# Normalised large-kernel convolution with generated middle taps, 1x1 fusion and residual

A Trainium2 kernel in raw Bass, and a series of changes to it. Each change is traced through the code, then its result is given.

The kernel takes 16 images of 64 by 192 by 192, group-normalises them, convolves 16 channels with a 13 by 13 kernel whose middle taps carry a 3 by 3 part generated per image, fuses all channels with one matrix product and adds the input back. ACT, DVE and PE each walk an `image` body of six steps, two row groups per step, with steps 1 to 3 in a `Fori`. PE accumulates three convolution parts and the fusion in PSUM from fp16 high and low halves; ACT normalises, evacuates and makes high halves; DVE makes low halves, statistics, residuals and the small chain that prepares the next image. The SP and Pool queues load the input and the attention rows. Semaphores order all of it: in the image loop a wait's count is computed from the group, the piece, the step s or the image b, and `prep_dve` counts 35 links per image.

## The inputs

The reference program's inputs, by name, type and shape:

~~~text
x: float32 [16, 64, 192, 192]
L0_conv_w1: float32 [8, 16]
L0_conv_b1: float32 [8]
L0_conv_w2: float32 [144, 8]
L0_conv_b2: float32 [144]
L0_conv_lk_filter: float32 [16, 16, 13, 13]
L0_conv_fusion_w: float32 [64, 64]
L0_conv_fusion_b: float32 [64]
~~~

## The kernel

This version passes the check below. Parts that the changes do not touch are left out, as marked.

~~~python
from contextlib import ExitStack
import concourse.bass as bass
from concourse import mybir
F32 = mybir.dt.float32
F16 = mybir.dt.float16
ALU = mybir.AluOpType
ACT = mybir.ActivationFunctionType
AX = mybir.AxisListType
B, C, H, W = 16, 64, 192, 192
ATT = 16
IDT = C - ATT
HID = 8
LK, SK = 13, 3
PH, PW = 4, 2
NQ = H // PH
BY, BM = 4, 4
T = 12
TS = T // 2
P4 = NQ // T
P8 = 2 * P4
NW = W // 4
MW = NW + 1
PIX = P4 * 2 * W
HALF = 2 * W
R = 16
ZROWS = NQ + 1
ZS = 64.0
WS = 1024.0
WF = 48.0
TINY = 1e-30
MID = [(by, m) for by in (1, 2) for m in (0, 1)]
BLOCKS = MID + [(by, m) for by in range(BY) for m in range(-1, BM - 1) if (by, m) not in MID]
NM, NB = len(MID), len(BLOCKS)
NS = NB - NM
NPOS = PH * PW
NT = SK * SK
GN_EPS = 1e-5
EDGE = 6
CHAIN = 35
SCALES_AT = 11
MIDS_AT = 24
_C = {}
# ... lines 43 to 47 left out
NCONST = _at
def build(nc, x, wbase, consts, tap, out):
    with ExitStack() as ctx:
        def sb(name, shape, dt=F32):
            return ctx.enter_context(nc.sbuf_tensor(name, shape, dt))
        def ps(name, shape):
            return ctx.enter_context(nc.psum_tensor(name, shape, F32))
        def sem(name):
            return ctx.enter_context(nc.semaphore(name))
# ... lines 57 to 152 left out
        mid_high = sem("mid_high")
        mid_ready = sem("mid_ready")
        a_high = sem("a_high")
        a_ready = sem("a_ready")
        apart = sem("apart")
        block = ctx.enter_context(nc.Block())
        def c(name):
            a, n = _C[name]
            return cst[:, a:a + n]
        def mid(e):
            n = NM * NPOS
            return m_sum[:, :] if e == 2 else w_mid[:, e * n:(e + 1) * n, :].rearrange("p n m -> p (n m)")
        def same(e):
            return (s_sum if e == 2 else s_base[:, e:e + 1, :]).rearrange("p s n -> p (s n)")
        def place(f, j, e):
            on, oyl = j // 2, j % 2
            return f[96:128, :].rearrange("p (a l n o) -> p a l n o", a=P4, l=2, o=4)[:, :, oyl, :, 2 * on + e]
# ... lines 170 to 172 left out
        def images(eng, image):
            image(eng, 0, 0, True, False)
            with eng.Fori(0, (B - 2) // 2) as i:
                image(eng, 2 * i + 1, 1, False, False)
                image(eng, 2 * i + 2, 0, False, False)
            image(eng, B - 1, (B - 1) % 2, False, True)
        def wait_apart(eng, waited, count):
            eng.wait_ge(waited, count)
            eng.sem_inc(apart, 1)
        def parts_of_x():
            for k in range(2):
                yield k, slice(48 * k, 48 * k + 48), slice(ATT, C)
                yield k, slice(96 + 16 * k, 112 + 16 * k), slice(0, ATT)
        @block.sync
        def _(sp):
            def load_x(b, t, slot, landed, before=None):
                if before is not None:
                    wait_apart(sp, landed, before)
                for k, part, ch in parts_of_x():
                    sp.dma_start(xr[part, bass.ds(slot, 1), :].rearrange("c s (p n) -> c (s p) n", p=P4),
                                 x_v[bass.ds(b, 1), k, ch, bass.ds(P4 * t, P4), :].rearrange("b c p n -> (b c) p n")
                                 ).then_inc(landed, 16)
            def store(b, t, slot, m):
                wait_apart(sp, out_ready, m + 1)
                for k, part, ch in parts_of_x():
                    sp.dma_start(out_v[bass.ds(b, 1), k, ch, bass.ds(P4 * t, P4), :].rearrange("b c p n -> (b c) p n"),
                                 xr[part, bass.ds(slot, 1), :].rearrange("c s (p n) -> c (s p) n", p=P4)
                                 ).then_inc(x_store, 16)
                wait_apart(sp, x_store, 64 * (m + 1))
            for m in range(T):
                load_x(0, m, m, x_first[m % 4], 64 * (m // 4) if m >= 4 else None)
            for k in range(R - T):
                if k == 1:
                    sp.wait_ge(same_ready, 3)
                load_x(1, k, T + k, x_load[k % 2], 64 * (k // 2) if k >= 2 else None)
            with sp.Fori(0, B - 2) as b:
                with sp.Fori(0, 4) as g:
# ... lines 210 to 228 left out
        def z_parts(t):
            both = [(0, 64), (64, 128)]
            if isinstance(t, int) and t == 0:
                return [(0, 1, 0, [(32, 64), (96, 128)]), (1, 5, 1, both)]
            if isinstance(t, int) and t == T - 1:
                return [(46, 2, 0, both), (48, 1, 2, [(0, 32), (64, 96)])]
            return [(P4 * t + 2, P4, 0, both)]
        def z_wide_parts(t):
            return [(q0, n, r0, [(0, 128)] if parts[0] == (0, 64) else parts) for q0, n, r0, parts in z_parts(t)]
        SETUP = 14
        @block.gpsimd
        def _(pool):
            def load_att(b, t, par, s):
                if s is not None:
                    pool.wait_ge(z_norm, s - 1)
                for ix in range(PW):
                    for h in range(2):
                        if isinstance(t, int) and t == 0:
                            p0, n, r0 = 0, 5 + h, 1 - h
                        elif isinstance(t, int) and t == T - 1:
                            p0, n, r0 = 45 + h, 3 - h, 0
                        else:
                            p0, n, r0 = P4 * t + 1 + h, P4, 0
                        at = 64 * ix + 32 * h
# ... lines 253 to 260 left out
            def largest(b):
                wait_apart(pool, prep_dve, CHAIN * b + 19)
                nc.gpsimd.partition_all_reduce(wmax[:, :], kmax[:, :], 128,
                                               bass.bass_isa.ReduceOp.max).then_inc(max_ready, 1)
            def image(eng, b, par, first, last):
                with eng.Fori(1, T // 2 - 1) as j:
                    for u in range(2):
                        load_att(b, 2 * j + u, u, b * T + 2 * j + u)
                for t in (T - 2, T - 1):
                    load_att(b, t, t % 2, b * T + t)
                if not last:
                    for t in (0, 1):
                        load_att(b + 1, t, t, (b + 1) * T + t)
                    largest(b + 1)
# ... lines 275 to 277 left out
        def _(act):
# ... lines 279 to 282 left out
            act.dma_start(taps[:, :, :], tap.rearrange("p (n t) -> p n t", t=NT)).then_inc(const_load, 16)
            def evacuate(g, par):
                act.wait_ge(fuse_done, g + 1)
                nc.scalar.activation(fus[:, :, 0:HALF], fus[:, :, 0:HALF], ACT.Identity,
                                     bias=c("fb"), scale=unscale[:, par:par + 1]).then_inc(fused_ready, 1)
            def identity_part(g, par):
                for h in range(P4):
                    if not (isinstance(g, int) and g == 0):
                        act.wait_ge(f_split, P4 * g + h - 3)
                    src = xr[0:96, bass.ds(g % R, 1), h * HALF:(h + 1) * HALF].rearrange("p s n -> p (s n)")
                    nc.scalar.activation(f_z[:, h, :], src, ACT.Identity,
                                         bias=shf[0:96, par, 0:1], scale=scl[0:96, par, 0:1]).then_inc(f_norm, 1)
            def conv_part(g, h, s, e):
                act.wait_ge((even_ready, odd_ready)[e], s + 1)
                if h == 0 and e == 0 and not (isinstance(g, int) and g == 0):
                    act.wait_ge(fuse_done, g - 1)
                y = (y_even, y_odd)[e]
                for j in range(4):
                    last = nc.scalar.activation(place(f_hi[:, h, :], j, e), y[32 * j:32 * j + 32, P4 * h:P4 * h + P4, :], ACT.Copy)
                last.then_inc(f_conv, 1)
            def move_a(s, par):
                act.wait_ge(conv_done[0], s + 1)
                if not (isinstance(s, int) and s == 0):
                    act.wait_ge(f_ready, 2 * s)
                a = conv[:, 0, 0:P8 * MW].rearrange("p (a n) -> p a n", a=P8)
                nc.scalar.activation(y_odd[0:64, :, :], a[64:128, :, 0:NW], ACT.Copy, scale=cscale[64:128, par:par + 1])
                nc.scalar.activation(y_odd[64:128, :, :], a[0:64, :, 1:MW], ACT.Copy,
                                     scale=cscale[0:64, par:par + 1]).then_inc(a_moved, 1)
            def copy_b(s, par):
                act.wait_ge(conv_done[1], s + 1)
                nc.scalar.activation(y_even[:, :, :], conv[:, 1, 0:P8 * NW].rearrange("p (a n) -> p a n", a=P8), ACT.Copy,
                                     scale=cscale[:, par:par + 1]).then_inc(b_copied, 1)
            def z_piece(t, par, ipar, s):
                act.wait_ge(att_load[par], 128 * ((s - par) // 2 + 1) if isinstance(s, int) else (s - par) * 64 + 128)
                if not (isinstance(s, int) and s == 0):
                    act.wait_ge(z_ready, s)
                for q0, n, r0, parts in z_parts(t):
                    for a, b in parts:
                        j0 = 2 if a < 64 else 0
                        last = nc.scalar.activation(z_f[a:b, r0:r0 + n, j0:j0 + W], raw[a:b, par, r0:r0 + n, :], ACT.Identity,
                                                    bias=shf[a:b, ipar, 1:2], scale=scl[a:b, ipar, 1:2])
                last.then_inc(z_norm, 1)
                act.wait_ge(z_norm, s + 1)
                for q0, n, r0, parts in z_wide_parts(t):
                    for a, b in parts:
                        for e in range(2):
                            nc.scalar.activation(z_hi[a:b, e, bass.ds(q0, n), :], z_f[a:b, r0:r0 + n, e:4 * MW:4], ACT.Copy)
                act.wait_ge(z_added, s + 1)
                for q0, n, r0, parts in z_wide_parts(t):
                    for a, b in parts:
                        last = nc.scalar.activation(z_hi[a:b, 2, bass.ds(q0, n), :], z_sum[a:b, r0:r0 + n, :], ACT.Copy)
                last.then_inc(z_high, 1)
            def prep_root(b):
                act.wait_ge(prep_dve, CHAIN * b + 4)
                nc.scalar.activation(root[:, :], vg[:, :], ACT.Sqrt).then_inc(root_ready, 1)
            def prep_hidden(b):
                act.wait_ge(prep_dve, CHAIN * b + 14)
                nc.scalar.activation(hid[:, :], hpre[:, :], ACT.Gelu).then_inc(hid_ready, 1)
            def high_of(b, e, s):
                act.wait_ge(prep_dve, CHAIN * b + MIDS_AT)
                if s is not None:
                    act.wait_ge(conv_done[e], s)
                nc.scalar.activation(w_hi[:, e, 0:NM, :].rearrange("p k m -> p (k m)"), mid(e), ACT.Copy,
                                     scale=wscale[:, 0:1]).then_inc(mid_high, 1)
            def high_of_fusion(b, par):
                act.wait_ge(prep_dve, CHAIN * b + CHAIN)
                nc.scalar.activation(a_hi[:, par, :], c("fw"), ACT.Copy, scale=avec[:, 0:1]).then_inc(a_high, 1)
            def image(eng, b, par, first, last):
                def step(t):
                    s = b * TS + t
                    at = t if isinstance(t, int) else None
                    old = 1 - par if at == 0 else par
                    begin = first and at == 0
                    ahead = at == TS - 1 and not last
                    if not begin:
                        conv_part(2 * s - 2, 0, s - 1, 1)
                        conv_part(2 * s - 1, 1, s - 1, 0)
                        conv_part(2 * s - 1, 1, s - 1, 1)
                    if at == 0 and not first:
                        high_of(b, 2, s)
                        high_of_fusion(b, par)
                    if at != TS - 1:
                        z_piece(2 * t + 2, 0, par, 2 * s + 2)
                    if not begin:
                        evacuate(2 * s - 2, old)
                    identity_part(2 * s, par)
                    if ahead:
                        prep_root(b + 1)
                    move_a(s, par)
                    if at != TS - 1:
                        z_piece(2 * t + 3, 1, par, 2 * s + 3)
                    elif not last:
                        act.wait_ge(prep_dve, CHAIN * (b + 1) + SCALES_AT)
                        z_piece(0, 0, 1 - par, 2 * s + 2)
                        z_piece(1, 1, 1 - par, 2 * s + 3)
                        copy_b(s, par)
                        prep_hidden(b + 1)
                    identity_part(2 * s + 1, par)
                    if not begin:
                        evacuate(2 * s - 1, old)
                    if not ahead:
                        copy_b(s, par)
                    else:
                        high_of(b + 1, 0, s + 1)
                        high_of(b + 1, 1, s + 1)
                    conv_part(2 * s, 0, s, 0)
                step(0)
                with eng.Fori(1, TS - 2) as t:
                    step(t)
                step(TS - 2)
                step(TS - 1)
            for e in range(3):
                act.wait_ge(setup_chain, SETUP + (7 if e == 2 else 6))
                nc.scalar.activation(w_hi[:, e, NM:NB, :].rearrange("p k m -> p (k m)"), same(e), ACT.Copy,
                                     scale=wscale[:, 0:1]).then_inc(same_high, 1)
            act.wait_ge(zeroed, 9)
            prep_root(0)
            act.wait_ge(prep_dve, SCALES_AT)
            for k in range(2):
                z_piece(k, k, 0, k)
            prep_hidden(0)
            for e in range(3):
                high_of(0, e, None)
            high_of_fusion(0, 0)
            images(act, image)
            steps, lpar = B * TS, (B - 1) % 2
            conv_part(2 * steps - 2, 0, steps - 1, 1)
            conv_part(2 * steps - 1, 1, steps - 1, 0)
            conv_part(2 * steps - 1, 1, steps - 1, 1)
            evacuate(2 * steps - 2, lpar)
            evacuate(2 * steps - 1, lpar)
        @block.vector
        def _(dve):
            def residual(g):
                dve.wait_ge(fused_ready, g + 1)
                dst = xr[:, bass.ds(g % R, 1), :].rearrange("p s (a n) -> p (s a) n", a=P4)
                nc.vector.tensor_tensor(dst, dst, fus[:, :, 0:HALF], ALU.add).then_inc(out_ready, 1)
            def identity_split(g, k):
                if not (isinstance(g, int) and g < 2):
                    dve.wait_ge(fuse_done, g - 1)
                for h in range(P4 + 1):
                    if h < P4:
                        dve.wait_ge(f_norm, P4 * g + h + 1)
                        nc.vector.tensor_copy(f_hi[0:96, k, h * HALF:(h + 1) * HALF], f_z[:, h, :]).then_inc(f_cast, 1)
                    if h > 0:
                        at = slice((h - 1) * HALF, h * HALF)
                        dve.wait_ge(f_cast, P4 * g + h)
                        nc.vector.tensor_tensor(f_lo[0:96, k, at], f_z[:, h - 1, :], f_hi[0:96, k, at],
                                                ALU.subtract).then_inc(f_split, 1)
            def conv_low(g, h, e):
                dve.wait_ge(f_conv, 2 * g + e + 1)
                y = (y_even, y_odd)[e]
                for j in range(4):
                    last = nc.vector.tensor_tensor(place(f_lo[:, h, :], j, e), y[32 * j:32 * j + 32, P4 * h:P4 * h + P4, :],
                                                   place(f_hi[:, h, :], j, e), ALU.subtract)
                if e == 1:
                    last.then_inc(f_ready, 1)
            def even_columns(s, par):
                dve.wait_ge(a_moved, s + 1)
                dve.wait_ge(b_copied, s + 1)
                nc.vector.tensor_tensor(y_odd[:, :, :], y_odd[:, :, :], y_even[:, :, :], ALU.add).then_inc(ab_ready, 1)
                dve.wait_ge(ab_ready, s + 1)
                a = conv[:, 0, 0:P8 * MW].rearrange("p (a n) -> p a n", a=P8)[:, :, 0:NW]
                nc.vector.scalar_tensor_tensor(out=y_even[:, :, :], in0=a, scalar=cscale[:, par:par + 1], in1=y_even[:, :, :],
                                               op0=ALU.mult, op1=ALU.add).then_inc(even_ready, 1)
            def odd_columns(s, par):
                dve.wait_ge(conv_done[2], s + 1)
                dve.wait_ge(even_ready, s + 1)
                nc.vector.scalar_tensor_tensor(out=y_odd[:, :, :], in0=conv[:, 2, 0:P8 * NW].rearrange("p (a n) -> p a n", a=P8),
                                               scalar=cscale[:, par:par + 1], in1=y_odd[:, :, :],
                                               op0=ALU.mult, op1=ALU.subtract).then_inc(odd_ready, 1)
            def z_split(t, s):
                dve.wait_ge(z_norm, s + 1)
                for q0, n, r0, parts in z_wide_parts(t):
                    for a, b in parts:
                        last = nc.vector.tensor_tensor(z_sum[a:b, r0:r0 + n, :], z_f[a:b, r0:r0 + n, 1:4 * MW:4],
                                                       z_f[a:b, r0:r0 + n, 2:4 * MW:4], ALU.add)
                last.then_inc(z_added, 1)
                dve.wait_ge(z_high, s + 1)
                dve.wait_ge(z_added, s + 1)
                for q0, n, r0, parts in z_wide_parts(t):
                    for a, b in parts:
                        rows = bass.ds(q0, n)
                        for e in range(2):
                            nc.vector.tensor_tensor(z_lo[a:b, e, rows, :], z_f[a:b, r0:r0 + n, e:4 * MW:4],
                                                    z_hi[a:b, e, rows, :], ALU.subtract)
                        last = nc.vector.tensor_tensor(z_lo[a:b, 2, rows, :], z_sum[a:b, r0:r0 + n, :],
                                                       z_hi[a:b, 2, rows, :], ALU.subtract)
                last.then_inc(z_ready, 1)
            def statistics(t, m, landed, count):
                dve.wait_ge(landed, count)
                for n in range(3):
                    nc.vector.bn_stats(stats[:, bass.ds(3 * t + n, 1), :].rearrange("p s n -> p (s n)"),
                                       xr[:, bass.ds(m % R, 1), 512 * n:512 * n + 512].rearrange("p s n -> p (s n)")
                                       ).then_inc(stat_done, 1)
            linked = [0]
            def link_of(b, first):
                linked[0] = first
                def link(ins):
                    ins.then_inc(prep_dve, 1)
                    linked[0] += 1
                    dve.wait_ge(prep_dve, CHAIN * b + linked[0])
                return link
            def prepare_mean(b):
                link = link_of(b, 0)
                wait_apart(dve, stat_done, 3 * T * b + 3 * T)
                link(nc.vector.bn_aggr(st[:, 0:2], stats[:, :, :].rearrange("p s n -> p (s n)")))
            def prepare_variance(b):
                link = link_of(b, 1)
                dve.wait_ge(group_mean, b + 1)
                link(nc.vector.tensor_tensor(st[:, 2:3], st[:, 0:1], small[:, 0:1], ALU.subtract))
                link(nc.vector.scalar_tensor_tensor(out=st[:, 3:4], in0=st[:, 2:3], scalar=st[:, 2:3], in1=st[:, 1:2],
                                                    op0=ALU.mult, op1=ALU.add))
                dve.wait_ge(group_stats, b + 1)
                link(nc.vector.tensor_scalar(vg[:, :], small[:, 7:12:4], GN_EPS, None, ALU.add))
            def prepare_scales(b, par):
                link = link_of(b, 4)
                dve.wait_ge(root_ready, b + 1)
                link(nc.vector.reciprocal(rstd[:, :], root[:, :]))
                link(nc.vector.tensor_tensor(newt[:, :], rstd[:, :], rstd[:, :], ALU.mult))
                link(nc.vector.tensor_tensor(newt[:, :], newt[:, :], vg[:, :], ALU.mult))
                link(nc.vector.tensor_scalar(newt[:, :], newt[:, :], -0.5, 1.5, ALU.mult, ALU.add))
                link(nc.vector.tensor_tensor(rstd[:, :], rstd[:, :], newt[:, :], ALU.mult))
                link(nc.vector.tensor_scalar(scl[:, par, :], rstd[:, :], ZS, None, ALU.mult))
                link(nc.vector.scalar_tensor_tensor(out=shf[:, par, :], in0=small[:, 4:9:4], scalar=-1.0, in1=scl[:, par, :],
                                                    op0=ALU.mult, op1=ALU.mult))
                link(nc.vector.tensor_tensor(pooled[:, :], small[:, 14:15], rstd[:, 1:2], ALU.mult))
                link(nc.vector.tensor_scalar(pw1[:, :], c("w1"), pooled[:, 0:1], None, ALU.mult))
            def prepare_kernel(b):
                link = link_of(b, 13)
                dve.wait_ge(hidden_pre, b + 1)
                link(nc.vector.tensor_tensor(hpre[:, :], small[:, 16:16 + HID], c("b1"), ALU.add))
                dve.wait_ge(hid_ready, b + 1)
                link(nc.vector.tensor_tensor(kprod[:, :, :], c("w2").rearrange("p (t j) -> p t j", j=HID),
                                             hid[:, :].rearrange("p (o j) -> p o j", o=1).to_broadcast([128, NT, HID]), ALU.mult))
                link(nc.vector.tensor_reduce(kern[:, :], kprod[:, :, :], AX.X, ALU.add))
                link(nc.vector.tensor_tensor(kern[:, :], kern[:, :], c("b2"), ALU.add))
                link(nc.vector.tensor_reduce(kmax[:, :], kern[:, :], AX.X, ALU.max, apply_absolute_value=True))
                link(nc.vector.tensor_tensor(kmax[:, :], kmax[:, :], lkmax[:, :], ALU.max))
                link(nc.vector.tensor_tensor(vprod[:, :, :], taps[:, :, :],
                                             kern[:, :].rearrange("p (o t) -> p o t", o=1).to_broadcast([128, 2 * NM * NPOS, NT]),
                                             ALU.mult))
                link(nc.vector.tensor_reduce(vtap[:, :], vprod[:, :, :], AX.X, ALU.add))
                link(nc.vector.tensor_tensor(w_mid[:, :, :],
                                             vtap[:, :].rearrange("p (n o) -> p n o", o=1).to_broadcast([128, 2 * NM * NPOS, ATT]),
                                             c("delta").rearrange("p (o m) -> p o m", o=1).to_broadcast([128, 2 * NM * NPOS, ATT]), ALU.mult))
                link(nc.vector.tensor_tensor(w_mid[:, :, :], w_mid[:, :, :],
                                             m_base[:, :, :, :].rearrange("p e k (n m) -> p (e k n) m", m=ATT), ALU.add))
                link(nc.vector.tensor_tensor(m_sum[:, :], mid(0), mid(1), ALU.add))
            def prepare_results(b, par):
                link = link_of(b, MIDS_AT)
                dve.wait_ge(max_ready, b + 1)
                link(nc.vector.tensor_scalar(wsafe[:, :], wmax[:, :], TINY, None, ALU.max))
                link(nc.vector.tensor_scalar(avec[:, :], wsafe[:, :], c("rows")[:, 0:1], c("rows")[:, 1:2], ALU.mult, ALU.add))
                link(nc.vector.scalar_tensor_tensor(out=fscale[:, 0:1], in0=wsafe[:, :], scalar=magmax[:, 1:2], in1=magmax[:, 0:1],
                                                    op0=ALU.mult, op1=ALU.max))
                link(nc.vector.tensor_scalar(fscale[:, 0:1], fscale[:, 0:1], TINY, None, ALU.max))
                link(nc.vector.reciprocal(fscale[:, 1:2], fscale[:, 0:1]))
                link(nc.vector.tensor_scalar(fscale[:, 1:2], fscale[:, 1:2], WS, None, ALU.mult))
                link(nc.vector.tensor_tensor(avec[:, :], avec[:, :], fscale[:, 1:2], ALU.mult))
                link(nc.vector.tensor_scalar(unscale[:, par:par + 1], fscale[:, 0:1], 1.0 / WS, None, ALU.mult))
                link(nc.vector.tensor_tensor(wsafe[:, :], wsafe[:, :], wscale[:, :], ALU.mult))
                link(nc.vector.reciprocal(wsafe[:, :], wsafe[:, :]))
                link(nc.vector.tensor_scalar(cscale[:, par:par + 1], wsafe[:, :], 1.0 / ZS, None, ALU.mult))
            def low_of(b, e):
                dve.wait_ge(mid_high, 3 * b + e + 1)
                nc.vector.scalar_tensor_tensor(out=w_lo[:, e, 0:NM, :].rearrange("p k m -> p (k m)"),
                                               in0=mid(e), scalar=wscale[:, 0:1],
                                               in1=w_hi[:, e, 0:NM, :].rearrange("p k m -> p (k m)"),
                                               op0=ALU.mult, op1=ALU.subtract).then_inc(mid_ready, 1)
            def low_of_fusion(b, par):
                dve.wait_ge(a_high, b + 1)
                nc.vector.scalar_tensor_tensor(out=a_lo[:, par, :], in0=c("fw"), scalar=avec[:, 0:1], in1=a_hi[:, par, :],
                                               op0=ALU.mult, op1=ALU.subtract).then_inc(a_ready, 1)
            def image(eng, b, par, first, last):
                def stat(t):
                    odd = (t if isinstance(t, int) else stat_odd[0]) % 2
                    count = 64 * (6 * b + (t - odd) // 2 + 1) if isinstance(t, int) else 64 * (6 * b + 1) + 32 * (t - odd)
                    statistics(t, (b + 1) * T + t, x_load[odd], count)
                stat_odd = [0]
                def step(t):
                    s = b * TS + t
                    at = t if isinstance(t, int) else None
                    begin = first and at == 0
                    ahead = at == TS - 1 and not last
                    if not begin:
                        conv_low(2 * s - 2, 0, 1)
                        if at == 0:
                            identity_split(2 * s - 1, 1)
                        conv_low(2 * s - 1, 1, 0)
                        conv_low(2 * s - 1, 1, 1)
                    if at == 0 and not first:
                        low_of(b, 2)
                        low_of_fusion(b, par)
                    if ahead:
                        stat(2 * t + 1)
                        prepare_mean(b + 1)
                    if at != TS - 1:
                        z_split(2 * t + 2, 2 * s + 2)
                    if not begin:
                        residual(2 * s - 2)
                    if not last and at != TS - 1:
                        stat_odd[0] = 0
                        stat(2 * t)
                    if ahead:
                        prepare_variance(b + 1)
                        prepare_scales(b + 1, 1 - par)
                    identity_split(2 * s, 0)
                    if ahead:
                        z_split(0, 2 * s + 2)
                        z_split(1, 2 * s + 3)
                        even_columns(s, par)
                        prepare_kernel(b + 1)
                    else:
                        if at != TS - 1:
                            z_split(2 * t + 3, 2 * s + 3)
                        if not last:
                            stat_odd[0] = 1
                            stat(2 * t + 1)
                    if not begin:
                        residual(2 * s - 1)
                    if not ahead:
                        even_columns(s, par)
                    if ahead:
                        low_of(b + 1, 0)
                        low_of(b + 1, 1)
                        prepare_results(b + 1, 1 - par)
                    else:
                        if at == TS - 2 and not last:
                            stat(T - 2)
                        identity_split(2 * s + 1, 1)
                    conv_low(2 * s, 0, 0)
                    odd_columns(s, par)
                step(0)
                with eng.Fori(1, TS - 2) as t:
                    step(t)
                step(TS - 2)
                step(TS - 1)
            nc.vector.memset(z_f[:, :, :], 0.0).then_inc(zeroed, 1)
            for q, h in ((0, 0), (ZROWS - 1, 1)):
                for ix in range(PW):
                    for z in (z_hi, z_lo):
                        at = 64 * ix + 32 * h
                        nc.vector.memset(z[at:at + 32, :, q, :], 0.0).then_inc(zeroed, 1)
            for t in range(2):
                statistics(t, t, x_first[t % 4], 64 * (t // 4 + 1))
            count = [0]
            def setup(ins):
                ins.then_inc(setup_chain, 1)
                count[0] += 1
                dve.wait_ge(setup_chain, count[0])
            def magnitude(out_, in_):
                setup(nc.vector.scalar_tensor_tensor(out=out_, in0=in_, scalar=-1.0, in1=in_, op0=ALU.mult, op1=ALU.max))
            dve.wait_ge(const_load, 32)
            magnitude(abs1[:, :], c("w1"))
            magnitude(absb[:, :], c("b1"))
            magnitude(abs2[:, :], c("w2"))
            magnitude(absb2[:, :], c("b2"))
            setup(nc.vector.tensor_reduce(frow[:, :], c("fw"), AX.X, ALU.max, apply_absolute_value=True))
            setup(nc.vector.tensor_tensor(mags[:, 0:1], frow[:, :], c("rows")[:, 1:2], ALU.mult))
            setup(nc.vector.tensor_tensor(mags[:, 1:2], frow[:, :], c("rows")[:, 0:1], ALU.mult))
            dve.wait_ge(bound_sum, 1)
            setup(nc.vector.tensor_tensor(hpre[:, :], absb[:, :], small[:, 16:16 + HID], ALU.add))
            setup(nc.vector.tensor_tensor(kprod[:, :, :], abs2[:, :].rearrange("p (t j) -> p t j", j=HID),
                                          hpre[:, :].rearrange("p (o j) -> p o j", o=1).to_broadcast([128, NT, HID]), ALU.mult))
            setup(nc.vector.tensor_reduce(kern[:, :], kprod[:, :, :], AX.X, ALU.add))
            setup(nc.vector.tensor_tensor(kern[:, :], kern[:, :], absb2[:, :], ALU.add))
# ... lines 650 to 671 left out
            for t in range(6, T):
                statistics(t, t, x_first[t % 4], 64 * (t // 4 + 1))
            prepare_mean(0)
            prepare_variance(0)
            prepare_scales(0, 0)
            for k in range(2):
                z_split(k, k)
            prepare_kernel(0)
            for e in range(3):
                low_of(0, e)
            prepare_results(0, 0)
            low_of_fusion(0, 0)
            images(dve, image)
            steps = B * TS
            conv_low(2 * steps - 2, 0, 1)
            conv_low(2 * steps - 1, 1, 0)
            conv_low(2 * steps - 1, 1, 1)
            residual(2 * steps - 2)
            residual(2 * steps - 1)
        @block.tensor
        def _(pe):
            def group_means(b):
                pe.wait_ge(prep_dve, CHAIN * b + 1)
                nc.tensor.matmul(small[:, 0:1], c("gx"), st[:, 0:1], start=True, stop=True).then_inc(group_mean, 1)
            def group_all(b):
                pe.wait_ge(prep_dve, CHAIN * b + 3)
                for n, m in enumerate(("gx", "ga", "ca")):
                    last = nc.tensor.matmul(small[:, 4 + 4 * n:8 + 4 * n], c(m), st[:, :], start=True, stop=True)
                last.then_inc(group_stats, 1)
            def generator(b):
                pe.wait_ge(prep_dve, CHAIN * b + 13)
                nc.tensor.matmul(small[:, 16:16 + HID], c("ones"), pw1[:, :], start=True, stop=True).then_inc(hidden_pre, 1)
            def convolve(e, t, s, between):
                at = t if isinstance(t, int) else None
                wide = MW if e == 0 else NW
                out = conv[:, e, 0:P8 * wide].rearrange("p (a n) -> p a n", a=P8)
                whole = (0, 0) if at == TS - 1 else (BY - 1, 0)
                order = [BLOCKS.index(whole)] + [k for k in range(NM, NB) if BLOCKS[k] != whole] + list(range(NM))
                for i, k in enumerate(order):
                    if i in between:
                        between[i]()
                    by, m = BLOCKS[k]
                    n0, n1 = max(0, -m), min(wide, MW - m)
                    a0 = 1 if by == 0 and at == 0 else 0
                    a1 = P8 - 1 if by == BY - 1 and at == TS - 1 else P8
                    rows = bass.ds(P8 * t + by - 1 + a0, a1 - a0)
                    for n, (w, z) in enumerate(((w_hi, z_hi), (w_hi, z_lo), (w_lo, z_hi))):
                        last = nc.tensor.matmul(out[:, a0:a1, n0:n1], w[:, e, k, :], z[:, e, rows, n0 + m:n1 + m],
                                                start=(i == 0 and n == 0), stop=(i == NB - 1 and n == 2))
                last.then_inc(conv_done[e], 1)
            def fuse(g, k, par):
                pe.wait_ge(f_ready, g + 1)
                if not (isinstance(g, int) and g == 0):
                    pe.wait_ge(out_ready, g)
                for a in range(P4):
                    for n, (w, f) in enumerate(((a_hi, f_hi), (a_hi, f_lo), (a_lo, f_hi))):
                        last = nc.tensor.matmul(fus[:, a, 0:HALF], w[:, par, :], f[:, k, a * HALF:(a + 1) * HALF],
                                                start=(n == 0), stop=(n == 2))
                last.then_inc(fuse_done, 1)
            def image(eng, b, par, first, last):
                def step(t):
                    s = b * TS + t
                    at = t if isinstance(t, int) else None
                    old = 1 - par if at == 0 else par
                    in_a, in_b, in_c = {}, {}, {}
                    if not (first and at == 0):
                        in_a[13] = lambda: fuse(2 * s - 2, 0, old)
                        in_b[13] = lambda: fuse(2 * s - 1, 1, old)
                    if at == TS - 1 and not last:
                        in_b[0] = lambda: group_means(b + 1)
                        in_b[4] = lambda: group_all(b + 1)
                        in_b[11] = lambda: generator(b + 1)
                    if at == 0:
                        in_a[NS] = lambda: wait_apart(pe, mid_ready, 3 * b + 1)
                        in_b[NS] = lambda: wait_apart(pe, mid_ready, 3 * b + 2)
                        in_c[NS] = lambda: wait_apart(pe, mid_ready, 3 * b + 3)
                    pe.wait_ge(z_ready, 2 * s + 2)
                    if not (first and at == 0):
                        pe.wait_ge(even_ready, s)
                    convolve(0, t, s, in_a)
                    if not (first and at == 0):
                        pe.wait_ge(b_copied, s)
                    convolve(1, t, s, in_b)
                    if not (first and at == 0):
                        pe.wait_ge(odd_ready, s)
                    convolve(2, t, s, in_c)
                    if at == 0:
                        wait_apart(pe, a_ready, b + 1)
                step(0)
                with eng.Fori(1, TS - 2) as t:
                    step(t)
                step(TS - 2)
                step(TS - 1)
            pe.wait_ge(setup_chain, 1)
            nc.tensor.matmul(small[:, 16:16 + HID], c("ones"), abs1[:, :], start=True, stop=True).then_inc(bound_sum, 1)
            group_means(0)
            group_all(0)
            generator(0)
            pe.wait_ge(same_ready, 3)
            images(pe, image)
            fuse(B * T - 2, 0, (B - 1) % 2)
            fuse(B * T - 1, 1, (B - 1) % 2)
def layouts(x, w1, b1, w2, b2, lk, fw, fb):
    import numpy as np
    ix, iy, ci = np.meshgrid(np.arange(PW), np.arange(PH), np.arange(ATT), indexing="ij")
    ix, iy, ci = ix.ravel(), iy.ravel(), ci.ravel()
    ox, oyl, oyh, co = np.meshgrid(np.arange(PW), np.arange(2), np.arange(2), np.arange(ATT), indexing="ij")
    ox, oy, co = ox.ravel(), (2 * oyh + oyl).ravel(), co.ravel()
    wbase = np.zeros((128, 2, NB, 128), lk.dtype)
    tap = np.zeros((128, 2, NM, NPOS, NT), np.float16)
    for e in range(2):
        for k, (by, m) in enumerate(BLOCKS):
            ky = PH * by + iy[:, None] - oy[None, :]
            kx = 2 * (2 * m + ix[:, None] - ox[None, :] + 2) + e
            ok = (ky >= 0) & (ky < LK) & (kx >= 0) & (kx < LK)
            p, o = np.nonzero(ok)
            wbase[p, e, k, o] = lk[co[o], ci[p], ky[p, o], kx[p, o]]
            ty, tx = ky - (LK - SK) // 2, kx - (LK - SK) // 2
            ok = (ty >= 0) & (ty < SK) & (tx >= 0) & (tx < SK)
            if k < NM:
                p, o = np.nonzero(ok[:, ::ATT])
                tap[p, e, k, o, (SK * ty + tx)[:, ::ATT][p, o]] = 1.0
            else:
                assert not ok.any()
    kk = np.concatenate([np.repeat([0, 1], IDT), np.repeat([0, 1], ATT)])
    cc = np.concatenate([np.tile(np.arange(ATT, C), 2), np.tile(np.arange(ATT), 2)])
# ... lines 798 to 819 left out
def kernel(**inputs):
# ... lines 821 to 827 left out
    args = [nc.dram_tensor(n, a.shape, mybir.dt.from_np(a.dtype), kind="ExternalInput").ap() for n, a in arrays.items()]
    out = nc.dram_tensor("out", (B, C, H, W), F32, kind="ExternalOutput").ap()
# ... lines 830 to 833 left out
~~~

## The check

Each version is built for the chip and then run in the instruction-level simulator with its race detector on. The run must end, and the outputs must be finite and agree with the reference within bounds. A version can fail by a data race (a PSUM bank conflict among them), a semaphore race, a deadlock, NaN or inf, wrong values, a read of memory that it has not written, or a refusal by the build. The simulator fills memory that was never written with NaN and refuses most reads of bytes that still belong to an earlier tile.

## Change 1, to the kernel above

~~~diff
--- before.py
+++ after.py
@@ -363,29 +363,26 @@
                         high_of_fusion(b, par)
                     if at != TS - 1:
                         z_piece(2 * t + 2, 0, par, 2 * s + 2)
+                    identity_part(2 * s, par)
                     if not begin:
                         evacuate(2 * s - 2, old)
-                    identity_part(2 * s, par)
-                    if ahead:
-                        prep_root(b + 1)
                     move_a(s, par)
                     if at != TS - 1:
                         z_piece(2 * t + 3, 1, par, 2 * s + 3)
                     elif not last:
+                        prep_root(b + 1)
                         act.wait_ge(prep_dve, CHAIN * (b + 1) + SCALES_AT)
                         z_piece(0, 0, 1 - par, 2 * s + 2)
-                        z_piece(1, 1, 1 - par, 2 * s + 3)
-                        copy_b(s, par)
                         prep_hidden(b + 1)
                     identity_part(2 * s + 1, par)
-                    if not begin:
-                        evacuate(2 * s - 1, old)
-                    if not ahead:
-                        copy_b(s, par)
-                    else:
+                    copy_b(s, par)
+                    if ahead:
+                        z_piece(1, 1, 1 - par, 2 * s + 3)
                         high_of(b + 1, 0, s + 1)
                         high_of(b + 1, 1, s + 1)
                     conv_part(2 * s, 0, s, 0)
+                    if not begin:
+                        evacuate(2 * s - 1, old)
                 step(0)
                 with eng.Fori(1, TS - 2) as t:
                     step(t)
@@ -567,51 +564,45 @@
                     ahead = at == TS - 1 and not last
                     if not begin:
                         conv_low(2 * s - 2, 0, 1)
-                        if at == 0:
-                            identity_split(2 * s - 1, 1)
                         conv_low(2 * s - 1, 1, 0)
                         conv_low(2 * s - 1, 1, 1)
                     if at == 0 and not first:
                         low_of(b, 2)
                         low_of_fusion(b, par)
                     if ahead:
+                        stat(T - 1)
+                        prepare_mean(b + 1)
+                    elif not last:
+                        if at == 0:
+                            stat(0)
+                        stat_odd[0] = 1
                         stat(2 * t + 1)
-                        prepare_mean(b + 1)
                     if at != TS - 1:
                         z_split(2 * t + 2, 2 * s + 2)
                     if not begin:
                         residual(2 * s - 2)
-                    if not last and at != TS - 1:
-                        stat_odd[0] = 0
-                        stat(2 * t)
+                    identity_split(2 * s, 0)
                     if ahead:
                         prepare_variance(b + 1)
                         prepare_scales(b + 1, 1 - par)
-                    identity_split(2 * s, 0)
-                    if ahead:
                         z_split(0, 2 * s + 2)
-                        z_split(1, 2 * s + 3)
-                        even_columns(s, par)
                         prepare_kernel(b + 1)
                     else:
                         if at != TS - 1:
                             z_split(2 * t + 3, 2 * s + 3)
                         if not last:
-                            stat_odd[0] = 1
-                            stat(2 * t + 1)
+                            stat_odd[0] = 0
+                            stat(2 * t + 2)
+                    even_columns(s, par)
+                    if ahead:
+                        prepare_results(b + 1, 1 - par)
+                        z_split(1, 2 * s + 3)
+                        low_of(b + 1, 0)
+                        low_of(b + 1, 1)
+                    identity_split(2 * s + 1, 1)
+                    conv_low(2 * s, 0, 0)
                     if not begin:
                         residual(2 * s - 1)
-                    if not ahead:
-                        even_columns(s, par)
-                    if ahead:
-                        low_of(b + 1, 0)
-                        low_of(b + 1, 1)
-                        prepare_results(b + 1, 1 - par)
-                    else:
-                        if at == TS - 2 and not last:
-                            stat(T - 2)
-                        identity_split(2 * s + 1, 1)
-                    conv_low(2 * s, 0, 0)
                     odd_columns(s, par)
                 step(0)
                 with eng.Fori(1, TS - 2) as t:
@@ -735,16 +726,16 @@
                     old = 1 - par if at == 0 else par
                     in_a, in_b, in_c = {}, {}, {}
                     if not (first and at == 0):
-                        in_a[13] = lambda: fuse(2 * s - 2, 0, old)
-                        in_b[13] = lambda: fuse(2 * s - 1, 1, old)
+                        in_a[11] = lambda: fuse(2 * s - 2, 0, old)
+                        in_b[11] = lambda: fuse(2 * s - 1, 1, old)
                     if at == TS - 1 and not last:
-                        in_b[0] = lambda: group_means(b + 1)
+                        in_b[1] = lambda: group_means(b + 1)
                         in_b[4] = lambda: group_all(b + 1)
-                        in_b[11] = lambda: generator(b + 1)
+                        in_b[10] = lambda: generator(b + 1)
                     if at == 0:
-                        in_a[NS] = lambda: wait_apart(pe, mid_ready, 3 * b + 1)
-                        in_b[NS] = lambda: wait_apart(pe, mid_ready, 3 * b + 2)
-                        in_c[NS] = lambda: wait_apart(pe, mid_ready, 3 * b + 3)
+                        in_a[NS] = lambda: pe.wait_ge(mid_ready, 3 * b + 1)
+                        in_b[NS] = lambda: pe.wait_ge(mid_ready, 3 * b + 2)
+                        in_c[NS] = lambda: pe.wait_ge(mid_ready, 3 * b + 3)
                     pe.wait_ge(z_ready, 2 * s + 2)
                     if not (first and at == 0):
                         pe.wait_ge(even_ready, s)
~~~

The change reorders the ACT and DVE work inside `step`, moves the `fuse`, `group_means` and `generator` slots in the PE's convolutions, and replaces `wait_apart` on `mid_ready` with plain `pe.wait_ge`. Two things are to be checked: whether every wait in the last step of an image is met by work not queued behind it, and whether the middle-block matmuls read `w_hi` and `w_lo` only after `mid_ready` arrives.

In the last step PE's `generator(b + 1)`, at slot 10 of convolution 1, awaits link 13 of `prep_dve`. On the way there DVE passes `residual(2 * s - 2)` and `identity_split(2 * s, 0)`, which need `fuse_done` 2s-1 from slot 11 of convolution 0, then `group_mean` and `group_stats` from slots 1 and 4, then `root_ready`. ACT's `prep_root(b + 1)` stands behind `move_a(s, par)`, which needs `conv_done[0]` s+1 and `f_ready` 2s, from convolution 0 and `conv_low(2 * s - 1, 1, 1)`. Piece 0's `z_piece` and `z_split` precede `prep_hidden` and `prepare_kernel`; `copy_b` then feeds `even_columns`, and piece 1, `high_of` and `low_of` follow in one order on both engines. No producer is queued behind its consumer. In the other steps ACT and DVE take the z pieces in one order too, and `stat(2 * t + 2)` reads the ring slot that group 2s-2 held, behind `residual(2 * s - 2)`.

`order` puts blocks 0 to 3 at slots 12 to 15 and `NS` is 12, so each `mid_ready` wait is issued ahead of the first middle matmul. `low_of` posts `mid_ready` on writing `w_lo`, after waiting for `mid_high`, which `high_of` posts on writing `w_hi`. Both halves are complete there.

Verdict: it passes the check.

Result: the version passed the check.

## Change 2, on top of change 1

This one passes the check and is taken as given; a later change starts from it.

~~~diff
--- before.py
+++ after.py
@@ -733,9 +733,9 @@
                         in_b[4] = lambda: group_all(b + 1)
                         in_b[10] = lambda: generator(b + 1)
                     if at == 0:
-                        in_a[NS] = lambda: pe.wait_ge(mid_ready, 3 * b + 1)
-                        in_b[NS] = lambda: pe.wait_ge(mid_ready, 3 * b + 2)
-                        in_c[NS] = lambda: pe.wait_ge(mid_ready, 3 * b + 3)
+                        in_a[NS] = lambda: wait_apart(pe, mid_ready, 3 * b + 1)
+                        in_b[NS] = lambda: wait_apart(pe, mid_ready, 3 * b + 2)
+                        in_c[NS] = lambda: wait_apart(pe, mid_ready, 3 * b + 3)
                     pe.wait_ge(z_ready, 2 * s + 2)
                     if not (first and at == 0):
                         pe.wait_ge(even_ready, s)
~~~

## Change 3, on top of change 2

~~~diff
--- before.py
+++ after.py
@@ -564,6 +564,8 @@
                     ahead = at == TS - 1 and not last
                     if not begin:
                         conv_low(2 * s - 2, 0, 1)
+                        if at == 0:
+                            identity_split(2 * s - 1, 1)
                         conv_low(2 * s - 1, 1, 0)
                         conv_low(2 * s - 1, 1, 1)
                     if at == 0 and not first:
~~~

The change adds a call of `identity_split(2 * s - 1, 1)` between the first two `conv_low` calls in the first step of every image but the first. Two things are to be checked: whether `f_cast` and `f_split` advance by exactly `P4` per group, as their waits assume, and whether `f_z` still holds group `2 * s - 1` whenever `identity_split` reads it for that group.

`identity_split` waits for `f_cast` at `P4 * g + h` and posts it four times a call. The version it starts from already runs `identity_split(2 * s + 1, 1)` in every step, so image 0 splits groups 0 to 11 and leaves `f_cast` and `f_split` at 48. In image 1's step 0, s is 6 and the added call splits group 11 again. It copies columns 0 to 383 of `f_hi` at k = 1, then the first subtract asks for `f_cast` 45, long since met. That subtract reads `f_hi` with no wait ordering it after the copy.

For group 11 `f_z` holds: `identity_part(2 * s, par)` stands behind a `z_piece` whose `z_added` DVE posts after the added call. But `f_split` runs 60 ahead by image 15, whose last step has no `z_piece` between its `identity_part` calls, so `f_z` can be overwritten before group 190 is split. The `f_hi` read, in image 1, is met first. There the intervening second copy would spare a chip, by the Trainium skill's "VectorE: DVE Perf Modes".

Verdict: it fails with a data race.

Result: the version failed with a data race.

~~~text
RaceCondition: Single-core race (core 0)
READ(f_hi) without proper synchronization with prior op WRITE(f_hi) which is DVE instruction #474, but this READ is only synchronized with DVE instructions through #469.
Prior Instruction I-4650 : DVE TensorCopy wait:S[f_norm]>=R[DVE_tmp_4647] out=[dt.float16@f_hi_set+1536:[[3072, 96], [1, 384]]] in=[dt.float32@f_z_set:[[1536, 96], [1, 384]]]  update:S[f_cast]++1
Current Instruction I-4656 : DVE TensorTensor wait:S[f_cast]>=R[DVE_tmp_4647] out=[dt.float16@f_lo_set+1536:[[3072, 96], [1, 384]]] in=[dt.float32@f_z_set:[[1536, 96], [1, 384]], dt.float16@f_hi_set+1536:[[3072, 96], [1, 384]]] op=AluOpType.subtract  update:S[f_split]++1
~~~

## Change 4, to the kernel above

~~~diff
--- before.py
+++ after.py
@@ -735,12 +735,12 @@
                     old = 1 - par if at == 0 else par
                     in_a, in_b, in_c = {}, {}, {}
                     if not (first and at == 0):
-                        in_a[13] = lambda: fuse(2 * s - 2, 0, old)
-                        in_b[13] = lambda: fuse(2 * s - 1, 1, old)
+                        in_a[11] = lambda: fuse(2 * s - 2, 0, old)
+                        in_b[11] = lambda: fuse(2 * s - 1, 1, old)
                     if at == TS - 1 and not last:
-                        in_b[0] = lambda: group_means(b + 1)
+                        in_b[1] = lambda: group_means(b + 1)
                         in_b[4] = lambda: group_all(b + 1)
-                        in_b[11] = lambda: generator(b + 1)
+                        in_b[10] = lambda: generator(b + 1)
                     if at == 0:
                         in_a[NS] = lambda: wait_apart(pe, mid_ready, 3 * b + 1)
                         in_b[NS] = lambda: wait_apart(pe, mid_ready, 3 * b + 2)
~~~

The change moves both `fuse` calls from slot 13 to slot 11 of their convolutions, `group_means` from slot 0 to 1, and `generator` from slot 11 to 10. Two things are to be checked: whether `f_ready` and `out_ready` reach the counts `fuse` awaits without work queued behind it on PE, and whether `prep_dve` reaches the counts `group_means` and `generator` await before `conv_done[1]` is needed.

`fuse(2 * s - 2, 0, old)` awaits `f_ready` 2s-1 and `out_ready` 2s-2. The first comes from `conv_low(2 * s - 2, 0, 1)`, first on DVE in the step, fed by ACT's first `conv_part` and by `odd_ready` s, hence by the previous step's convolution 2. The second comes from the previous step's last `residual`. `fuse(2 * s - 1, 1, old)` awaits `f_ready` 2s, from `conv_low(2 * s - 1, 1, 1)`, and `out_ready` 2s-1, from `residual(2 * s - 2)`. That residual follows `evacuate(2 * s - 2, old)` and so `fuse_done` 2s-1, posted in convolution 0. All of it is ahead on PE.

`group_means` awaits link 1, which `prepare_mean(b + 1)` makes from statistics alone. Links 2 to 4 take `group_mean` from slot 1 and `group_stats` from slot 4. ACT runs `prep_root(b + 1)` before `move_a` and `copy_b`, and DVE finishes `prepare_scales`, link 13, before `even_columns`. `generator` at slot 10 asks for link 13, so it is met while `conv_done[1]` is first awaited later, in `copy_b`.

Verdict: it passes the check.

Result: the version passed the check.
